# A change to a kernel

A Trainium2 kernel in raw Bass. Each change is traced through the code before it is run; then its result is given, and at the end why.

## The inputs

From the reference program:

~~~python
kernel_name = 'mk_conv_attn_hybrid_d2_conv_nchw512_r2_37b21f'
~~~

The reference program's inputs, by name, type and shape:

~~~text
x: float32 [16, 256, 32, 32]
L0_conv_Wq: float32 [32, 256]
L0_conv_bq: float32 [32]
L0_conv_Wk: float32 [32, 256]
L0_conv_bk: float32 [32]
L0_conv_Wv: float32 [32, 256]
L0_conv_bv: float32 [32]
L0_conv_Wo: float32 [256, 32]
L0_conv_bo: float32 [256]
L0_conv_gamma: float32 [1]
L1_attn_K1_w: float32 [256, 256]
L1_attn_K1_b: float32 [256]
L1_attn_Q1_w: float32 [256, 256]
L1_attn_K2_w: float32 [256, 256]
L1_attn_K2_b: float32 [256]
L1_attn_Q2_w: float32 [256, 256]
L1_attn_V_w: float32 [256, 256]
L1_attn_lambda_q1: float32 [8, 1]
L1_attn_lambda_k1: float32 [8, 1]
L1_attn_lambda_q2: float32 [8, 1]
L1_attn_lambda_k2: float32 [8, 1]
L1_attn_gn_w: float32 [256]
L1_attn_gn_b: float32 [256]
L1_attn_out_w: float32 [256, 256]
L1_attn_out_b: float32 [256]
L1_ffn_router: float32 [256, 8]
L1_ffn_shared_gate: float32 [256, 128]
L1_ffn_shared_up: float32 [256, 128]
L1_ffn_shared_down: float32 [128, 256]
L1_ffn_W_gate: float32 [8, 256, 128]
L1_ffn_W_up: float32 [8, 256, 128]
L1_ffn_W_down: float32 [8, 128, 256]
~~~

## The kernel

This version passes the check below. Parts that the changes do not touch are left out, as marked.

~~~python
from contextlib import ExitStack
import numpy as np
import concourse.bass as bass
from concourse import mybir
F32 = mybir.dt.float32
F32R = mybir.dt.float32r
ACT = mybir.ActivationFunctionType
ALU = mybir.AluOpType
AX = mybir.AxisListType
P = 128
B, C, N = 16, 256, 1024
CT = C // P
NT = N // P
HALF = 512
NH = N // HALF
CR = 32
NR = N // P
HEADS, HD = 8, 32
UNITS = 2 * HEADS
SCALE = float(HD) ** -0.5
E, HID = 8, 128
NE = E + 1
CQ = 256
AUX = 96
KS = AUX + 2
NST, NP, NS = 3, 4, 2
PAIRS = NT // 2
GROUPS = 2
def sum_groups(u):
    return ((0, 1, 2, 3), (4, 5, 6, 7)) if u < UNITS - 1 else ((0, 1, 2), (3, 4, 5))
def alone(u):
    return () if u < UNITS - 1 else (6, 7)
ONES = UNITS * GROUPS + 1
BY_DVE = ((UNITS - 2) * NT + 6, (UNITS - 2) * NT + 7)
ADDED = [u * NT + kt for u in range(UNITS - 1) for group in sum_groups(u) for kt in group[1:]
         if kt != sum_groups(u)[1][1] and u * NT + kt not in BY_DVE]
LAST_ADDED = list(BY_DVE) + [(UNITS - 1) * NT + kt for group in sum_groups(UNITS - 1) for kt in group[1:]]
LN_EPS = 1e-5
W_QK = 0
W_V = W_QK + 4 * CT * C
W_O = W_V + CT * C
W_R = W_O + CT * C
W_GU = W_R + CT * E
W_DOWN = W_GU + NE * 2 * CT * HID
W_SEL = W_DOWN + NE * C
W_SPLIT = W_SEL + E
F_QKV = 0
F_WO = F_QKV + CT * 3 * CR
F_ID = F_WO + C
F_BLK = F_ID + P
F_IDX = F_BLK + P
F_VEC = F_IDX + NT * E
(V_BVK, V_BO, V_GAM, V_K1B, V_K2B, V_GNW, V_GNB, V_OUTB, V_LAM, V_BQ) = (
    0, 1, 3, 4, 6, 8, 10, 12, 14, 46)
F_ALL = F_VEC + V_BQ + CR
def adds(tile):
    u, kt = divmod(tile, NT)
    if u == UNITS - 1 or tile in BY_DVE:
        return len(ADDED)
    upto = max([kt] + [group[1] for group in sum_groups(u) if kt == group[0]])
    return sum(at <= u * NT + upto for at in ADDED)
def last_adds(tile):
    u, kt = divmod(tile, NT)
    upto = max([kt] + [group[1] for group in sum_groups(u) if kt == group[0]])
    return sum(at <= u * NT + upto for at in LAST_ADDED)
def ones_after(u, pair):
    late = {3: ((u, 0),), 1: ((u - 1, 1),)}.get(pair, ())
    return [(v, g) for v, g in late if v >= 0]
AHEAD = NT + 4
VALUES_AT = ((-1,), (0, 1, 2), (3, 4), (5, 6))
FIRST_VALUES_AT = ((), (1, 2), (3, 4), (5, 6))
PROJ_BESIDE = ((5, 1), (5, 2), (5, 3), (6, 0), (6, 1), (6, 2), (6, 3), (7, 0))
TURN_AT = (2 * NT - AHEAD) // 2 - 1
BACK_BANK = (0, 1, 4, 5)
SPARE = (4, 7)
def ring_order():
    before = [("proj", 0), ("proj", 1), ("proj", 2), ("score", 0, 0)]
    before += [("score", 0, q) for q in range(1, NT)] + [("turn", 0)]
    before += [("score", *divmod(n, NT)) for n in range(NT, AHEAD)]
    beside = {}
    for u in range(UNITS):
        for pair in range(PAIRS):
            items = [("score", *divmod(n, NT)) for n in (u * NT + 2 * pair + AHEAD, u * NT + 2 * pair + 1 + AHEAD)
                     if n < UNITS * NT]
            if (u, pair) in PROJ_BESIDE:
                items.insert(1, ("part", *divmod(PROJ_BESIDE.index((u, pair)), 2), 1))
            if pair == TURN_AT and u + 1 < UNITS:
                items.append(("turn", u + 1))
            beside[u, pair] = items
    return before, beside
VALUES_BEHIND = {("score", 0, q): (q - 1,) for q in range(2, NT)}
VALUES_BEHIND["proj", 2] = (0,)
VALUES_BEHIND["score", 1, 1] = (7,)
VALUE_BANK = (6, 7, 4, 5)
BEFORE, BESIDE = ring_order()
RING = BEFORE + [item for place in sorted(BESIDE) for item in BESIDE[place]]
RING_AT = {item: n for n, item in enumerate(RING)}
TAIL = UNITS * NT - AHEAD
LAST_EVEN = (len(RING) - 1) // 2 * 2
def exp_bank(k):
    return 2 if k >= TAIL and k % 2 else 4
SLOT_USES = [len(range(s, UNITS, NST)) for s in range(NST)]
STACK_DMAS, AUX_DMAS = 5, 2
PROJ_STEPS = 16
DVE_STEPS = 128
RECIPS, HEAD_AT = 2, 7
FIRST_STEPS = 10
NORM_AT = (UNITS - 1, 1)
TOKENS_AT, RESIDUAL_AT = 7, 15
def build(nc, x, w_split, w_full, out):
    ctx = ExitStack()
    with ctx:
        def sb(name, shape, dt=F32):
            return ctx.enter_context(nc.sbuf_tensor(name, shape, dt))
        def sem(name):
            return ctx.enter_context(nc.semaphore(name))
        wh = sb("w_hi", [P, W_SPLIT], F32R)
        wl = sb("w_lo", [P, W_SEL], F32R)
        wf = sb("w_full", [P, F_ALL])
        ones = sb("ones", [P, CR])
        gbo = sb("gamma_bo", [P, CT])
        nlam = sb("minus_lambda", [P, HEADS])
        xin = sb("x_tile", [P, CT, N])
        res = sb("residual", [P, CT, N])
        xh = sb("act_hi", [P, CT, N], F32R)
        xl = sb("act_lo", [P, CT, N], F32R)
        stage = sb("stage", [P, 2, 4, N])
        stack = sb("stack", [P, NST, 2, N], F32R)
        probs = sb("probs", [P, NP, N])
        psums = sb("prob_sums", [P, NS, N])
        vt = sb("v_tokens", [P, NT, C])
        ocm = xin
        oh = sb("o_head", [P, 2, CQ])
        rec = sb("recip_sum", [P, CQ])
        nm = sb("minus_max", [P, 2, NT])
# ... lines 136 to 146 left out
        on_sb = flat[:, 0:CT * N].rearrange("p (t n) -> p t n", t=CT)
        raw_rest = probs[:, :, :].rearrange("p s n -> p (s n)")[:, 0:W_SPLIT - W_DOWN]
        free = probs[:, :, :].rearrange("p s n -> p (s n)")
        th = free[:, 0:2 * HALF].rearrange("p (s n) -> p s n", s=2)
        hid = free[:, 2 * HALF:4 * HALF].rearrange("p (s n) -> p s n", s=2)
        hh, hl = (stack[:, slot, 0, :].rearrange("p (s n) -> p s n", s=2) for slot in range(2))
        k2_part = probs[:, NP - 1, 0:HALF]
        gu = free[:, 4 * HALF:5 * HALF]
        guu = free[:, 5 * HALF:6 * HALF]
        comb_t = free[0:E, 6 * HALF:8 * HALF]
        comb_bc = [psums[:, n // 2, (n % 2) * HALF:(n % 2 + 1) * HALF] for n in range(4)]
        comb_bc += [flat[:, 6144 + n * HALF:6144 + (n + 1) * HALF] for n in range(4)]
        lrow = flat[:, 3072:3072 + N]
        last_out = flat[:, 3072:3072 + CT * HALF].rearrange("p (t n) -> p t n", t=CT)
        ps = ctx.enter_context(nc.psum_tensor("psum", [P, 8, HALF], F32))
        def wide(slot):
            return ps[:, 2 - 2 * slot:4 - 2 * slot, :]
        def ident():
            return wf[:, F_ID:F_ID + P]
        def vec(c, n=1, rows=P):
            return wf[0:rows, F_VEC + c:F_VEC + c + n]
        def conv_small(c):
            return small[0:CR, 32 + c:33 + c]
# ... lines 170 to 175 left out
        step = sem("dve_step")
# ... lines 177 to 188 left out
        aux_in = [sem(f"aux_in{s}") for s in range(NST)]
        st_full, p_ready, pv_done = sem("st_filled"), sem("probs_ready"), sem("pv_done")
        proj_half = sem("projection_half")
        sum_pool, sum_pair, sum_dve = sem("sum_by_pool"), sem("pair_sum_by_dve"), sem("sum_by_dve")
        ones_done = sem("ones_done")
        o_first, o_second, oh_ready = sem("o_first_ready"), sem("o_second_ready"), sem("o_head_ready")
        o_in = [sem(f"o_in{s}") for s in range(2)]
# ... lines 196 to 201 left out
        comb_rows = nc.dram_tensor("combine_rows_dram", (E, N), F32).ap()
# ... lines 203 to 210 left out
        def _(sp):
# ... lines 212 to 219 left out
            def load_keys(n):
                sp.wait_ge(vk_ready, n * NH + NH)
                sp.dma_start(kt_sb.rearrange("p r c -> p (r c)"), qvk_sb[2 * CR:3 * CR, :]
                             .rearrange("p (a n) -> p a n", a=4)).then_inc(kt_in, 16)
            load_keys(0)
            def batch(b, following):
                def load_stack(u):
# ... lines 227 to 233 left out
                    if u < 2:
                        sp.wait_ge(proj_hi, b * PROJ_STEPS + 4 * m + 2)
                        sp.dma_start(*q_parts[1]).then_inc(stack_in[s], 16)
                        sp.wait_ge(ring_free, b * len(RING) + RING_AT["proj", 2 * m] + 1)
                        sp.dma_start(*q_parts[0]).then_inc(stack_in[s], 16)
                        sp.wait_ge(proj_hi, b * PROJ_STEPS + 4 * m + 4)
                        for dst, src in k_parts[:2]:
                            sp.dma_start(dst, src).then_inc(stack_in[s], 16)
                        if m == 0:
                            sp.wait_ge(ring_free, b * len(RING) + RING_AT["proj", 1] + 1)
                        else:
                            sp.wait_ge(k2_low, b + 1)
# ... lines 246 to 248 left out
                    for t, parts in ((2 * m, q_parts), (2 * m + 1, k_parts)):
                        if u in (NT, NT + 1) and t == 2 * m + 1:
                            sp.wait_ge(ring_free, b * len(RING) + RING_AT["part", t, 1, 1] + 1)
                        elif u >= NST and t == 2 * m:
                            sp.wait_ge(st_full, b * 2 * UNITS * NT + (u - NST + 1) * 2 * NT)
                        for dst, src in parts:
                            sp.dma_start(dst, src).then_inc(stack_in[s], 16)
                def load_aux(u):
                    sp.wait_ge(ring_free, b * len(RING) + RING_AT["turn", u] + 1)
                    for part in range(2 if u else 1):
                        sp.dma_start(stack[AUX + part:AUX + part + 1, u % NST, 0, :].bitcast(F32)
                                     .rearrange("p (t n) -> p t n", t=NT),
                                     mrow[:, part, :].bitcast(F32)).then_inc(aux_in[u % NST], 16)
                def save_head(h):
                    sp.wait_ge(oh_ready, b * HEADS + h + 1)
                    for c in range(4 if h < HEADS - 1 else 2):
                        sp.dma_start(ocm[HD * (h % 4):HD * (h % 4) + HD, h // 4, c * CQ:(c + 1) * CQ],
                                     oh[HD * c:HD * c + HD, h % 2, :]).then_inc(o_in[h % 2], 16)
# ... lines 267 to 269 left out
                for u in range(UNITS):
# ... lines 271 to 274 left out
                    if u % 2 and u >= 3:
                        save_head((u - 3) // 2)
                save_head(HEADS - 1)
                for t in range(CT):
                    if t == 0:
# ... lines 280 to 284 left out
                def save_rows(half):
                    cols = slice(half * HALF, (half + 1) * HALF)
                    sp.wait_ge(cb_row, b * NH + half + 1)
                    sp.dma_start(comb_rows[:, cols], comb_t[:, cols]).then_inc(cb_out, 16)
# ... lines 289 to 310 left out
        def _(pool):
# ... lines 312 to 314 left out
            with pool.Fori(0, B) as b:
# ... lines 316 to 319 left out
                for u in range(UNITS - 1):
                    for g, group in enumerate(sum_groups(u)):
                        n = u * GROUPS + g
                        total = psums[:, n % NS, :]
                        for kt in group[1:]:
                            k = u * NT + kt
# ... lines 326 to 329 left out
                            pool.wait_ge(p_ready, b * 2 * UNITS * NT + 2 * k + 2)
                            if kt == group[1] and n >= NS:
                                pool.wait_ge(ones_done, b * ONES + n - NS + 1)
                            if kt > group[1]:
                                pool.wait_ge(sum_pool, b * len(ADDED) + adds(k) - 1)
                            first = probs[:, (k - 1) % NP, :] if kt == group[1] else total
                            nc.gpsimd.tensor_tensor(total, first, probs[:, k % NP, :], ALU.add).then_inc(sum_pool, 1)
        @block.scalar
        def _(act):
# ... lines 339 to 344 left out
            def conv_vk(n, half):
                act.wait_ge(vk_full, n * NH + half + 1)
                nc.scalar.activation(qvk_sb[:, half * HALF:(half + 1) * HALF], ps[0:3 * CR, 2 + half, :],
                                     ACT.Identity, bias=bqvk).then_inc(vk_ready, 1)
            def conv_exp(n):
                act.wait_ge(a_max, n + 1)
                nc.scalar.activation(at_sb[:, 0, :], ps[0:CR, SPARE[0], C:C + CR], ACT.Exp, bias=conv_small(0),
                                     accum_out=conv_small(1)).then_inc(a_exp, 1)
# ... lines 353 to 366 left out
            def copy_tokens(n, half):
                for k in range(2):
                    act.wait_ge(l_stat, n * 4 + 2 * half + k + 1)
                    nc.scalar.activation(xt[:, 4 * half + 2 * k:4 * half + 2 * k + 2, :],
                                         ps[:, SPARE[k], :].rearrange("p (t c) -> p t c", t=2),
                                         ACT.Copy).then_inc(l_copied, 1)
            def token_deviation(n):
                act.wait_ge(t_var, n * 2 + 1)
                nc.scalar.activation(small[:, 64:72], small[:, 56:64], ACT.Sqrt).then_inc(t_sd, 1)
            def normalise_tokens(n, half):
                act.wait_ge(t_rs, n * 2 + 1)
                act.wait_ge(l_copied, n * 4 + 4)
                for tt in range(4 * half, 4 * half + 4):
                    last = nc.scalar.activation(xt[:, tt, :], xt[:, tt, :], ACT.Identity,
                                                bias=small[:, 80 + tt:81 + tt], scale=small[:, 72 + tt:73 + tt])
                last.then_inc(l_norm, 1)
            def take_high(n, half):
                for k in range(2):
                    act.wait_ge(back_full, n * 8 + 2 * half + k + 1)
                    nc.scalar.activation(xh[:, k, half * HALF:(half + 1) * HALF], ps[:, SPARE[k], :],
                                         ACT.Copy).then_inc(back_hi, 1)
            def keep_residual(n, t):
                act.wait_ge(x_used, n * 4 + 4)
                nc.scalar.activation(res[:, t, :], xin[:, t, :], ACT.Copy).then_inc(res_in, 1)
# ... lines 391 to 399 left out
            with act.Fori(0, B) as b:
                def layer_norm():
                    for k in range(4):
                        act.wait_ge(back_full, b * 8 + 4 + k + 1)
                        cols = slice((k // 2) * HALF, (k // 2 + 1) * HALF)
                        nc.scalar.activation(xh[:, k % 2, cols], ps[:, BACK_BANK[k], :], ACT.Copy).then_inc(back_hi, 1)
                def take_projection(t, half, g, src):
                    dst = stage[:, 0, t, half * HALF:(half + 1) * HALF].bitcast(F32R)
                    if t % 2 == 0:
                        ins = nc.scalar.activation(dst, src, ACT.Copy, scale=SCALE)
                    else:
                        ins = nc.scalar.activation(dst, src, ACT.Identity, bias=vec((V_K1B, V_K2B)[t // 2] + g))
                    ins.then_inc(proj_hi, 1)
                def project(t):
                    for half in range(NH):
                        if half:
                            act.wait_ge(ring_full, b * len(RING) + RING_AT["proj", t] + 1)
                        else:
                            act.wait_ge(proj_half, b * 3 + t + 1)
                        take_projection(t, half, 0, wide(RING_AT["proj", t] % 2)[:, half, :])
                def project_part(t, half, g):
                    act.wait_ge(ring_full, b * len(RING) + RING_AT["part", t, half, g] + 1)
                    take_projection(t, half, g, wide(RING_AT["part", t, half, g] % 2)[:, 0, :])
                def copy_values(k):
                    act.wait_ge(v_full, b * 4 + k + 1)
                    nc.scalar.activation(vt[:, 2 * k:2 * k + 2, :],
                                         ps[:, VALUE_BANK[k], :].rearrange("p (t c) -> p t c", t=2),
                                         ACT.Copy).then_inc(v_ready, 1)
# ... lines 428 to 434 left out
                for k in range(3):
                    copy_values(k)
                act.wait_ge(ring_free, b * len(RING) + RING_AT["turn", 0] + 1)
                nc.scalar.dma_start(stack[AUX + 1:AUX + 2, 0, 0, :].bitcast(F32).rearrange("p (t n) -> p t n", t=NT),
                                    mrow[:, 1, :].bitcast(F32)).then_inc(aux_in[0], 16)
                copy_values(3)
                for u in range(UNITS):
                    for kt in range(NT):
                        k = u * NT + kt
                        for item in BESIDE[u, kt // 2] if kt % 2 else []:
                            if item[0] == "part":
                                if item[1:] == (0, 0, 1):
                                    for s in range(NST):
                                        done = len(range(s, 8, NST))
                                        act.wait_ge(stack_in[s], (b * SLOT_USES[s] + done) * STACK_DMAS * 16)
                                project_part(*item[1:])
                        if k >= NP:
                            act.wait_ge(pv_done, b * UNITS * NT + k - NP + 1)
                            if k == NP or adds(k - NP) > adds(k - NP - 1):
                                act.wait_ge(sum_pool, b * len(ADDED) + adds(k - NP))
                            if k >= NT and kt == 0:
                                act.wait_ge(sum_pair, b * (UNITS - 1) + u)
                            if k - NP >= BY_DVE[0]:
                                act.wait_ge(sum_dve, b * len(LAST_ADDED) + last_adds(k - NP))
                        if k == NP - 1:
                            act.wait_ge(k2_rest, b + 1)
                        for half in range(2):
                            act.wait_ge(st_full, b * 2 * UNITS * NT + 2 * k + half + 1)
                            nc.scalar.activation(probs[:, k % NP, half * HALF:(half + 1) * HALF],
                                                 ps[:, exp_bank(k) + half, :], ACT.Exp).then_inc(p_ready, 1)
                def norm_coefficients(t):
                    act.wait_ge(g_var, b * CT + t + 1)
                    nc.scalar.activation(small[:, 104 + t:105 + t], small[:, 102 + t:103 + t], ACT.Sqrt,
                                         bias=small[:, 111:112]).then_inc(g_sd, 1)
                    act.wait_ge(g_coef, b * CT + t + 1)
                def norm_heads(t, half, dst):
                    return nc.scalar.activation(dst[:, t, half * HALF:(half + 1) * HALF], ocm[:, t, half * HALF:(half + 1) * HALF],
                                                ACT.Identity, scale=small[:, 106 + t:107 + t], bias=small[:, 108 + t:109 + t])
                norm_coefficients(0)
                for s in range(2):
                    act.wait_ge(o_in[s], (b * (HEADS // 2) + HEADS // 4) * 4 * 16)
                for half in range(NH):
                    norm_heads(0, half, on_sb)
                    norm_heads(0, half, xh).then_inc(on_hi, 1)
                act.wait_ge(oh_ready, (b + 1) * HEADS)
                for c in (2, 3):
                    h = HEADS - 1
                    nc.scalar.dma_start(ocm[HD * (h % 4):HD * (h % 4) + HD, h // 4, c * CQ:(c + 1) * CQ],
                                        oh[HD * c:HD * c + HD, h % 2, :]).then_inc(o_in[h % 2], 16)
                norm_coefficients(1)
                for s in range(2):
                    act.wait_ge(o_in[s], (b + 1) * (HEADS // 2) * 4 * 16)
                norm_heads(1, 0, on_sb).then_inc(on_first, 1)
                norm_heads(1, 1, xh).then_inc(on_hi, 1)
# ... lines 489 to 498 left out
                def hidden_hi(i):
                    act.wait_ge(f_hid, b * NH * NE + i + 1)
                    if i >= 2:
                        act.wait_ge(f_down, b * NH * NE + i - 1)
                    nc.scalar.activation(hh[:, i % 2, :], hid[:, i % 2, :], ACT.Copy).then_inc(f_hi, 1)
# ... lines 504 to 540 left out
        def _(dve):
# ... lines 542 to 560 left out
            def conv_q(n):
                dve.wait_ge(q_full, n + 1)
                v.tensor_copy(qt_sb, ps[:, SPARE[0], 0:NR * CR].rearrange("p (r c) -> p r c", r=NR)).then_inc(q_ready, 1)
            def conv_max(n):
                dve.wait_ge(a_full, n + 1)
                v.tensor_reduce(conv_small(0), ps[0:CR, SPARE[0], C:C + CR], AX.X, ALU.max, negate=True).then_inc(a_max, 1)
            def conv_probs(n):
                dve.wait_ge(a_exp, n + 1)
                v.reciprocal(conv_small(2), conv_small(1)).then_inc(a_rec, 1)
                dve.wait_ge(a_rec, n + 1)
                v.tensor_scalar(at_sb[:, 1:5, :], at_sb[:, 0:1, :].broadcast_to([CR, 4, CR]), conv_small(2),
                                None, ALU.mult).then_inc(a_ready, 1)
            def conv_wo(n):
                dve.wait_ge(a2_full, n + 1)
                v.tensor_scalar(a2_sb, ps[CR:2 * CR, SPARE[1], 0:C], wf[CR:2 * CR, F_VEC + V_GAM:F_VEC + V_GAM + 1], None, ALU.mult).then_inc(a2_ready, 1)
            def residual(n, half):
                cols = slice(half * HALF, (half + 1) * HALF)
                for t in range(CT):
                    k = CT * half + t
                    dve.wait_ge(c_full, n * 4 + 1 + k)
                    v.scalar_tensor_tensor(xin[:, t, cols], ps[:, SPARE[t], :], gbo[:, t:t + 1], xin[:, t, cols],
                                           ALU.add, ALU.add).then_inc(x_used, 1)
# ... lines 583 to 589 left out
            def link_from(base, ins):
                taken[0] += 1
                ins.then_inc(step, 1)
                dve.wait_ge(step, base + taken[0])
# ... lines 594 to 603 left out
            def statistics(n, base):
                for k in range(4):
                    dve.wait_ge(t_full, n * 8 + 4 + k + 1)
                    for tt in (2 * k, 2 * k + 1):
                        v.bn_stats(small[:, 112 + 6 * (tt % 8):118 + 6 * (tt % 8)],
                                   ps[:, 4 + (k + 2) % 4, (tt % 2) * C:(tt % 2 + 1) * C]).then_inc(step, 1)
                        taken[0] += 1
                variance(base)
# ... lines 612 to 623 left out
            def deviation(n, i, base):
                dve.wait_ge(t_sd, n * 2 + i + 1)
                link_from(base, v.reciprocal(small[:, 72:80], small[:, 64:72]))
                v.scalar_tensor_tensor(small[:, 80:88], small[:, 40:48], -0.5, small[:, 72:80],
                                       ALU.mult, ALU.mult).then_inc(t_rs, 1)
            def normalise(n, base):
                deviation(n, 1, base)
                dve.wait_ge(t_rs, n * 2 + 2)
                for k in (1, 3):
                    for tt in (2 * k, 2 * k + 1):
                        last = v.tensor_scalar(xt[:, tt, :], ps[:, 4 + (k + 2) % 4, (tt % 2) * C:(tt % 2 + 1) * C],
                                               small[:, 72 + tt:73 + tt], small[:, 80 + tt:81 + tt],
                                               ALU.mult, ALU.add)
                    last.then_inc(n_dve, 1)
            def take_low(n, half):
                for k in range(2):
                    cols = slice(half * HALF, (half + 1) * HALF)
                    dve.wait_ge(back_hi, n * 8 + 2 * half + k + 1)
                    v.tensor_tensor(xl[:, k, cols], ps[:, SPARE[k], :], xh[:, k, cols], ALU.subtract).then_inc(back_lo, 1)
            for half in range(NH):
                token_statistics(0, half)
            dve.wait_ge(l_stat, 4)
            variance(0)
            deviation(0, 0, 0)
            for half in range(NH):
                take_low(0, half)
            assert taken[0] == FIRST_STEPS, taken[0]
            with dve.Fori(0, B) as b:
                taken[0] = 0
                base = b * DVE_STEPS + FIRST_STEPS
                def link(ins):
                    link_from(base, ins)
                def layer_norm():
                    for k in range(4):
                        cols = slice((k // 2) * HALF, (k // 2 + 1) * HALF)
                        dve.wait_ge(back_hi, b * 8 + 4 + k + 1)
                        v.tensor_tensor(xl[:, k % 2, cols], ps[:, BACK_BANK[k], :], xh[:, k % 2, cols],
                                        ALU.subtract).then_inc(back_lo, 1)
                def ring_step(item):
                    n = RING_AT[item]
                    if item[0] != "proj":
                        dve.wait_ge(ring_full, b * len(RING) + n + 1)
                    flat_in = wide(n % 2).rearrange("p h n -> p (h n)")
                    if item[0] in ("proj", "part"):
                        t = item[1]
                        pieces = [(half, half, 0) for half in range(NH)] if item[0] == "proj" else [(item[2], 0, item[3])]
                        for half, at, g in pieces:
                            cols = slice(half * HALF, (half + 1) * HALF)
                            dve.wait_ge(proj_hi, b * PROJ_STEPS + 8 * g + 2 * t + half + 1)
                            dst, hi = stage[:, 1, t, cols].bitcast(F32R), stage[:, 0, t, cols]
                            bias = vec((V_K1B, V_K2B)[t // 2] + g)
                            last = v.scalar_tensor_tensor(dst, wide(n % 2)[:, at, :], SCALE if t % 2 == 0 else bias, hi,
                                                          ALU.mult if t % 2 == 0 else ALU.add, ALU.subtract)
                        last.then_inc(ring_free, 1)
                    elif item[0] == "score":
                        _, u, q = item
                        v.tensor_reduce(nm[:, u % 2, q:q + 1], flat_in, AX.X, ALU.max,
                                        negate=True).then_inc(ring_free, 1)
                    else:
                        u = item[1]
                        if u:
                            s = (u - 1) % NST
                            dve.wait_ge(aux_in[s], (b * SLOT_USES[s] + (u - 1) // NST + 1) * AUX_DMAS * 16)
                        rows = wide(n % 2)[0:NT, 0, 0:P]
                        link(v.tensor_copy(mrow[:, 0, :], rows))
                        v.tensor_tensor(mrow[:, 1, :], rows, mrow[:, 0, :],
                                        ALU.subtract).then_inc(ring_free, 1)
                def sum_recips(u, part):
                    if part == 0:
                        dve.wait_ge(ones_done, b * ONES + (u + 1) * GROUPS + u // (UNITS - 1))
                        if u:
                            dve.wait_ge(oh_ready if u % 2 == 0 else o_first, b * HEADS + (u + 1) // 2)
                    cols = slice(part * CQ // RECIPS, (part + 1) * CQ // RECIPS)
                    taken[0] += 1
                    v.reciprocal(rec[:, cols], ps[:, 6 + u % 2, CQ + cols.start:CQ + cols.stop]).then_inc(step, 1)
                def head_out(u):
                    h, bank = u // 2, 6 + u % 2
                    dve.wait_ge(step, base + taken[0])
                    if u % 2 == 0:
                        if h >= 2:
                            dve.wait_ge(o_in[h % 2], (b * (HEADS // 2) + h // 2) * 4 * 16)
                        v.tensor_tensor(oh[:, h % 2, :], ps[:, bank, 0:CQ], rec[:, :], ALU.mult).then_inc(o_first, 1)
                    else:
                        v.scalar_tensor_tensor(ps[:, bank, 0:CQ], ps[:, bank, 0:CQ], nlam[:, h:h + 1], rec[:, :],
                                               ALU.mult, ALU.mult).then_inc(o_second, 1)
                        dve.wait_ge(o_second, b * HEADS + h + 1)
                        v.tensor_tensor(oh[:, h % 2, :], ps[:, bank, 0:CQ], oh[:, h % 2, :],
                                        ALU.add).then_inc(oh_ready, 1)
                def head_statistics(h):
                    dve.wait_ge(oh_ready, b * HEADS + h + 1)
                    v.bn_stats(small[:, 112 + 6 * h:118 + 6 * h], oh[:, h % 2, :]).then_inc(step, 1)
                    taken[0] += 1
                def norm_sums(t):
                    dve.wait_ge(step, base + taken[0])
                    means = small[:, 113 + 24 * t:135 + 24 * t:3]
                    v.tensor_copy(small[:, 0:8], means).then_inc(step, 1)
                    taken[0] += 1
                    link(v.tensor_tensor(small[:, 40:48], means, means, ALU.mult))
                    link(v.scalar_tensor_tensor(small[:, 8:16], small[:, 114 + 24 * t:136 + 24 * t:3], 2.0 / CQ, small[:, 40:48],
                                                ALU.mult, ALU.add))
                    v.tensor_reduce(small[:, 88 + 4 * t:92 + 4 * t], small[:, 0:16].rearrange("p (a n) -> p a n", n=4), AX.X,
                                    ALU.add).then_inc(g_stat, 1)
                def norm_variance(t):
                    dve.wait_ge(g_full, b * CT + t + 1)
                    groups = ps[:, 4 * t, 0:4].rearrange("p (a s) -> p a s", s=2)
                    for side in range(2):
                        rows = slice(64 * side, 64 * side + 64)
                        v.tensor_copy(small[rows, 96 + 2 * t:98 + 2 * t], groups[rows, :, side]).then_inc(step, 1)
                        taken[0] += 1
                    dve.wait_ge(step, base + taken[0])
                    mean, square = small[:, 96 + 2 * t:97 + 2 * t], small[:, 97 + 2 * t:98 + 2 * t]
                    v.scalar_tensor_tensor(small[:, 102 + t:103 + t], mean, mean, square, ALU.mult, ALU.subtract,
                                           reverse1=True).then_inc(g_var, 1)
                def norm_rest(t):
                    scale, mean = small[:, 106 + t:107 + t], small[:, 96 + 2 * t:97 + 2 * t]
                    dve.wait_ge(g_sd, b * CT + t + 1)
                    link(v.reciprocal(scale, small[:, 104 + t:105 + t]))
                    link(v.tensor_tensor(scale, scale, vec(V_GNW + t), ALU.mult))
                    v.scalar_tensor_tensor(small[:, 108 + t:109 + t], mean, scale, vec(V_GNB + t), ALU.mult, ALU.subtract,
                                           reverse1=True).then_inc(g_coef, 1)
                    dve.wait_ge(g_coef, b * CT + t + 1)
                def norm_low(t, half):
                    cols = slice(half * HALF, (half + 1) * HALF)
                    if (t, half) == (1, 0):
                        dve.wait_ge(on_first, b + 1)
                    else:
                        dve.wait_ge(on_hi, b * 3 + NH * t + half + 1 - t)
                    v.tensor_tensor(xl[:, t, cols], on_sb[:, t, cols], xh[:, t, cols],
                                    ALU.subtract).then_inc(on_lo, 1)
                def pair_sum(u):
                    n, k = u * GROUPS + 1, u * NT + sum_groups(u)[1][1]
                    dve.wait_ge(p_ready, b * 2 * UNITS * NT + 2 * k + 2)
                    if u:
                        dve.wait_ge(ones_done, b * ONES + u * GROUPS)
                    v.tensor_tensor(psums[:, n % NS, :], probs[:, (k - 1) % NP, :], probs[:, k % NP, :],
                                    ALU.add).then_inc(sum_pair, 1)
                def ahead_of_score(u, kt):
                    if u and kt == 4:
                        sum_recips(u - 1, 1)
                def beside_score(u, kt):
                    if u % 2 and u >= 3 and kt == 1:
                        head_statistics((u - 3) // 2)
                    if u and kt == 3:
                        sum_recips(u - 1, 0)
                    if u < UNITS - 1 and kt == 5:
                        pair_sum(u)
                    if u == UNITS - 2 and kt == 5:
                        norm_sums(0)
                    if u == UNITS - 2 and kt == 6:
                        last_sum(u, 1, 6)
                    if u == UNITS - 1 and kt == NT - 2:
                        last_sum(u, 1, 5)
                    if u and kt == HEAD_AT:
                        head_out(u - 1)
                    if u == UNITS - 2 and kt == 7:
                        last_sum(u, 1, 7)
                def last_sum(u, g, kt):
                    group = sum_groups(u)[g]
                    n, k = u * GROUPS + g, u * NT + kt
                    total = psums[:, n % NS, :]
                    dve.wait_ge(p_ready, b * 2 * UNITS * NT + 2 * k + 2)
                    if u < UNITS - 1 and kt == group[2]:
                        dve.wait_ge(sum_pair, b * (UNITS - 1) + UNITS - 1)
                    elif kt == group[1]:
                        dve.wait_ge(ones_done, b * ONES + n - NS + 1)
                    else:
                        dve.wait_ge(sum_dve, b * len(LAST_ADDED) + last_adds(k) - 1)
                    first = probs[:, (k - 1) % NP, :] if kt == group[1] else total
                    v.tensor_tensor(total, first, probs[:, k % NP, :], ALU.add).then_inc(sum_dve, 1)
                def k2_low_part():
                    dve.wait_ge(proj_hi, b * PROJ_STEPS + 7)
                    v.scalar_tensor_tensor(stage[:, 1, 3, 0:HALF].bitcast(F32R), ps[:, 4, :], vec(V_K2B),
                                           stage[:, 0, 3, 0:HALF], ALU.add, ALU.subtract).then_inc(k2_low, 1)
                for item in BEFORE:
                    ring_step(item)
                    if item == ("proj", 2):
                        k2_low_part()
                for u in range(UNITS):
                    for pair in range(PAIRS):
                        kt = 2 * pair
                        for item in BESIDE[u, pair]:
                            if item[0] == "score":
                                ahead_of_score(u, kt)
                            ring_step(item)
                            if item[0] == "score":
                                beside_score(u, kt)
                                kt += 1
                        for at in range(kt, 2 * pair + 2):
                            ahead_of_score(u, at)
                            beside_score(u, at)
                        if u == UNITS - 1:
                            for g, at in (((0, 1),), ((0, 2),), ((1, 4),), ())[pair]:
                                last_sum(u, g, at)
                norm_variance(0)
                sum_recips(UNITS - 1, 0)
                norm_rest(0)
                sum_recips(UNITS - 1, 1)
                head_out(UNITS - 1)
                head_statistics(HEADS - 1)
                norm_sums(1)
                norm_low(0, 0)
                norm_variance(1)
                norm_rest(1)
                for s in range(2):
                    dve.wait_ge(o_in[s], (b + 1) * (HEADS // 2) * 4 * 16)
                def norm_by_dve(half, dst):
                    cols = slice(half * HALF, (half + 1) * HALF)
                    return v.tensor_scalar(dst[:, 1, cols], ocm[:, 1, cols], small[:, 107:108],
                                           small[:, 109:110], ALU.mult, ALU.add)
# ... lines 833 to 844 left out
                def r3(i):
                    return route[:, i, :].rearrange("p (t e) -> p t e", t=NT)
                def wide8(col):
                    return small[:, col:col + NT].unsqueeze(2).broadcast_to([P, NT, E])
# ... lines 849 to 872 left out
                def hidden_lo(i):
                    dve.wait_ge(f_hi, b * NH * NE + i + 1)
                    v.tensor_tensor(hl[:, i % 2, :], hid[:, i % 2, :], hh[:, i % 2, :], ALU.subtract).then_inc(f_lo, 1)
                def sum_out(half):
                    dve.wait_ge(f_down, b * NH * NE + (half + 1) * NE)
                    for t in range(CT):
                        cols = slice(half * HALF, (half + 1) * HALF)
                        onto = last_out[:, t, :] if half else res[:, t, cols]
                        v.tensor_tensor(onto, ps[:, t, :], onto, ALU.add).then_inc(f_out, 1)
# ... lines 882 to 935 left out
        def _(pe):
# ... lines 937 to 951 left out
            def conv_q(n):
                qr = qvk_sb[0:CR, :].rearrange("p (m r) -> p r m", r=NR)
                for r in range(NR):
                    last = nc.tensor.transpose(ps[:, SPARE[0], r * CR:(r + 1) * CR], qr[:, r, :],
                                               wf[0:CR, F_ID:F_ID + CR])
                last.then_inc(q_full, 1)
            def conv_vk(n):
                for kt in range(CT):
                    pe.wait_ge(x_in[kt], n * 16 + 16)
                    for half in range(NH):
                        last = mm(ps[0:3 * CR, 2 + half, :], wqvk[:, kt, :],
                                  xin[:, kt, half * HALF:(half + 1) * HALF], start=(kt == 0), stop=(kt == CT - 1))
                        if kt == CT - 1:
                            last.then_inc(vk_full, 1)
            def conv_scores(n):
                pe.wait_ge(q_ready, n + 1)
                pe.wait_ge(kt_in, n * 16 + 16)
                for r in range(NR):
                    last = mm(ps[0:CR, SPARE[0], C:C + CR], qt_sb[:, r, :], kt_sb[:, r, :], start=(r == 0), stop=(r == NR - 1))
                last.then_inc(a_full, 1)
            def conv_wo(n):
                pe.wait_ge(a_ready, n + 1)
                mm(ps[:, SPARE[1], 0:C], at_sb[:, 1:5, :].rearrange("p a c -> p (a c)"), wf[0:CR, F_WO:F_WO + C],
                   start=True, stop=True).then_inc(a2_full, 1)
            def conv_last(n, half):
                for t in range(CT):
                    if half:
                        pe.wait_ge(x_used, n * 4 + t + 1)
                    elif t == 0:
                        pe.wait_ge(a2_ready, n + 1)
                    mm(ps[:, SPARE[t], :], a2_sb[:, t * P:(t + 1) * P],
                       qvk_sb[CR:2 * CR, half * HALF:(half + 1) * HALF], start=True, stop=True).then_inc(c_full, 1)
# ... lines 984 to 1004 left out
            def first_projection(n, half):
                pe.wait_ge(back_lo, n * 8 + 2 * half + 2)
                return split_mm(wide(0)[:, half, :], W_QK, (C, P), slice(half * HALF, (half + 1) * HALF))
            conv_vk(0)
            pe.wait_ge(vk_ready, NH)
            conv_q(0)
            conv_scores(0)
            conv_wo(0)
            for half in range(NH):
                conv_last(0, half)
            for half in range(NH):
                first_tokens(0, half)
            for half in range(NH):
                first_back(0, half)
            first_projection(0, 0).then_inc(proj_half, 1)
            def tokens(n):
                for tt in range(NT):
                    if tt % 4 == 0:
                        pe.wait_ge(y1_act, n * 3 + (1, 3)[tt // 4])
                        pe.wait_ge(y1_dve, n + 1)
                    for ct in range(CT):
                        last = nc.tensor.transpose(ps[:, 4 + (tt // 2 + 2) % 4, (tt % 2) * C + ct * P:(tt % 2) * C + ct * P + P],
                                                   res[:, ct, tt * P:(tt + 1) * P], ident())
                    if tt % 2:
                        last.then_inc(t_full, 1)
            def norm_groups(b, t):
                pe.wait_ge(g_stat, b * CT + t + 1)
                mm(ps[:, 4 * t, 0:4], wf[:, F_BLK:F_BLK + P], small[:, 88 + 4 * t:92 + 4 * t],
                   start=True, stop=True).then_inc(g_full, 1)
            def attention(b):
                def ring_step(item):
                    n = RING_AT[item]
                    if n >= 2:
                        pe.wait_ge(ring_free, b * len(RING) + n - 1)
                    slot = wide(n % 2)
                    if item[0] == "proj":
                        t = item[1]
                        if item[1] == 0:
                            last = first_projection(b, 1)
                        if item[1] == 1:
                            pe.wait_ge(f_out, b * NH * CT + CT)
                        for half in range(NH) if item[1] else ():
                            last = split_mm(slot[:, half, :], W_QK + t * CT * C, (C, P),
                                            slice(half * HALF, (half + 1) * HALF))
                            if half == 0:
                                last.then_inc(proj_half, 1)
                    elif item[0] == "part":
                        _, t, half, g = item
                        last = split_mm(slot[:, 0, :], W_QK + t * CT * C + g * P, (C, P),
                                        slice(half * HALF, (half + 1) * HALF))
                    elif item[0] == "score":
                        _, u, q = item
                        s = u % NST
                        if q == 0:
                            pe.wait_ge(stack_in[s], (b * SLOT_USES[s] + u // NST + 1) * STACK_DMAS * 16)
                        for half in range(NH):
                            last = mm(slot[:, half, :], stack[0:AUX, s, 0, q * P:(q + 1) * P],
                                      stack[0:AUX, s, 1, half * HALF:(half + 1) * HALF], start=True, stop=True)
                    else:
                        u = item[1]
                        pe.wait_ge(ring_free, b * len(RING) + RING_AT["score", u, NT - 1] + 1)
                        last = nc.tensor.transpose(slot[0:NT, 0, 0:P], nm[:, u % 2, :], ident())
                    last.then_inc(ring_full, 1)
                def weighted(u, kt):
                    h, k, bank = u // 2, u * NT + kt, 6 + u % 2
                    pe.wait_ge(p_ready, b * 2 * UNITS * NT + 2 * k + 2)
                    if kt == 0 and u >= 2:
                        pe.wait_ge(oh_ready if u % 2 else o_first, b * HEADS + u // 2)
                    if kt in alone(u):
                        own = ones_mm(u, probs[:, k % NP, :], False)
                        if kt == NT - 1:
                            own.then_inc(ones_done, 1)
                    for c in range(4):
                        last = mm(ps[HD * c:HD * c + HD, bank, 0:CQ], vt[:, kt, HD * h:HD * h + HD],
                                  probs[:, k % NP, c * CQ:(c + 1) * CQ], start=(kt == 0),
                                  stop=(kt == NT - 1), skip_group_check=True)
                    last.then_inc(pv_done, 1)
                def ones_mm(u, tile, last):
                    for c in range(4):
                        ins = mm(ps[HD * c:HD * c + HD, 6 + u % 2, CQ:2 * CQ], ones[:, :],
                                 tile[:, c * CQ:(c + 1) * CQ], start=False, stop=last, skip_group_check=True)
                    return ins
                def add_up(u, g):
                    last = u * NT + sum_groups(u)[g][-1]
                    if last in LAST_ADDED:
                        pe.wait_ge(sum_dve, b * len(LAST_ADDED) + last_adds(last))
                    else:
                        pe.wait_ge(sum_pool, b * len(ADDED) + adds(last))
                    ones_mm(u, psums[:, (u * GROUPS + g) % NS, :], g == len(sum_groups(u)) - 1).then_inc(ones_done, 1)
                def values(tt):
                    if tt in (4, 6):
                        pe.wait_ge(k2_low if tt == 4 else k2_raw, b + 1)
                    n = 0
                    for kt in range(CT):
                        for xx, wt in ((xh, wh), (xh, wl), (xl, wh)):
                            last = mm(ps[:, VALUE_BANK[tt // 2], (tt % 2) * C:(tt % 2 + 1) * C], xx[:, kt, tt * P:(tt + 1) * P],
                                      wt[:, W_V + kt * C:W_V + (kt + 1) * C], start=(n == 0), stop=(n == 5))
                            n += 1
                    if tt % 2:
                        last.then_inc(v_full, 1)
                for item in BEFORE:
                    ring_step(item)
                    if item in (("proj", 2), ("score", 0, 1)):
                        half = int(item[0] == "score")
                        split_mm(ps[:, 4 + half, :], W_QK + 3 * CT * C, (C, P),
                                 slice(half * HALF, (half + 1) * HALF)).then_inc(k2_full, 1)
                    for tt in VALUES_BEHIND.get(item, ()):
                        values(tt)
                pe.wait_ge(v_ready, b * 4 + 4)
                for u in range(UNITS):
                    s = u % NST
                    pe.wait_ge(aux_in[s], (b * SLOT_USES[s] + u // NST + 1) * AUX_DMAS * 16)
                    for pair in range(PAIRS):
                        for kt in (2 * pair, 2 * pair + 1):
                            k = u * NT + kt
                            if k == 2:
                                ring_step(BESIDE[u, pair][0])
                            for half in range(NH):
                                if k == TAIL + 1:
                                    pe.wait_ge(ring_free, b * len(RING) + LAST_EVEN + 1)
                                elif k > TAIL:
                                    pe.wait_ge(p_ready, b * 2 * UNITS * NT + 2 * k + half - 3)
                                elif k >= 1:
                                    pe.wait_ge(p_ready, b * 2 * UNITS * NT + 2 * k + half - 1)
                                mm(ps[:, exp_bank(k) + half, :], stack[0:KS, s, 1, kt * P:(kt + 1) * P],
                                   stack[0:KS, s, 0, half * HALF:(half + 1) * HALF], start=True,
                                   stop=True).then_inc(st_full, 1)
                            if k == 2:
                                weighted(0, 0)
                            for item in BESIDE[u, pair][slice(int(k == 2), 2) if kt % 2 == 0 else slice(2, None)]:
                                if item[0] != "turn":
                                    ring_step(item)
                        if (u, pair) == NORM_AT:
                            norm_groups(b, 0)
                        if pair == 1:
                            for late in ones_after(u, pair):
                                add_up(*late)
                        for at in VALUES_AT[pair] if u else FIRST_VALUES_AT[pair]:
                            weighted(*divmod(u * NT + at, NT))
                        if pair == 3:
                            for late in ones_after(u, pair):
                                add_up(*late)
                        for item in BESIDE[u, pair]:
                            if item[0] == "turn":
                                ring_step(item)
                weighted(UNITS - 1, NT - 1)
                add_up(UNITS - 1, 1)
            def behind_attention(b):
                def layer_norm():
                    tokens(b)
                    pe.wait_ge(y1_act, b * 3 + 3)
                    conv_vk(b + 1)
                    for k in range(4):
                        if k % 2 == 0:
                            pe.wait_ge(n_act, b * 2 + k // 2 + 1)
                            pe.wait_ge(n_dve, b * 2 + k // 2 + 1)
                        for q in range(4):
                            tt = 4 * (k // 2) + q
                            last = nc.tensor.transpose(ps[:, BACK_BANK[k], q * P:(q + 1) * P],
                                                       xt[:, tt, (k % 2) * P:(k % 2 + 1) * P], ident())
                        last.then_inc(back_full, 1)
                def project_out(kt, half, low):
                    if low:
                        pe.wait_ge(on_lo, b * NH * CT + NH * kt + half + 1)
                    elif (kt, half) == (1, 0):
                        pe.wait_ge(on_hi_dve, b + 1)
                    else:
                        pe.wait_ge(on_hi, b * 3 + NH * kt + half + 1 - kt)
                    cols = slice(half * HALF, (half + 1) * HALF)
                    for k in (2 * half, 2 * half + 1):
                        w = W_O + kt * C + (k % 2) * P
                        for n, (wt, xx) in enumerate(((wh, xl),) if low else ((wh, xh), (wl, xh))):
                            last = mm(ps[:, k, :], wt[:, w:w + P], xx[:, kt, cols],
                                      start=False, stop=(kt == CT - 1 and low))
                        if kt == CT - 1 and low:
                            last.then_inc(y1_full, 1)
                pe.wait_ge(res_in, b * CT + CT)
                pe.wait_ge(g_var, b * CT + 1)
                for k in range(4):
                    mm(ps[:, k, :], ident(), res[:, k % 2, k // 2 * HALF:(k // 2 + 1) * HALF], start=True, stop=False)
                project_out(0, 0, False)
                norm_groups(b, 1)
                project_out(0, 1, False)
                project_out(0, 0, True)
                project_out(1, 0, False)
                project_out(0, 1, True)
                project_out(1, 0, True)
                project_out(1, 1, False)
                project_out(1, 1, True)
                layer_norm()
                for half in range(NH):
                    pe.wait_ge(back_lo, b * 8 + 4 + 2 * half + 2)
                    split_mm(ps[:, 6 + half, :], W_R, (E, P), slice(half * HALF, (half + 1) * HALF)).then_inc(r_full, 1)
                def turn_logits():
                    pe.wait_ge(r_rows, b * NH + NH)
                    nc.tensor.transpose(ps[:, 7, 0:P], lrow[:, 0:P], ident())
                    for tt in range(1, NT):
                        last = nc.tensor.transpose(ps[:, 7, tt * E:(tt + 1) * E], lrow[0:E, tt * P:(tt + 1) * P],
                                                   wf[0:E, F_ID:F_ID + E])
                    last.then_inc(r_full, 1)
                def down(i):
                    half, e = divmod(i, NE)
                    if i == 0:
                        pe.wait_ge(cb_row, b * NH + NH)
                    pe.wait_ge(f_lo, b * NH * NE + i + 1)
                    if e == 0 and half:
                        pe.wait_ge(f_out, b * NH * CT + CT + 1)
                    for t in range(CT):
                        if e == 0 and half and t:
                            pe.wait_ge(f_out, b * NH * CT + 2 * CT)
                        col = W_DOWN + e * C + t * P
                        for n, (wt, hx) in enumerate(((wh, hh), (wl, hh), (wh, hl))):
# ... lines 1217 to 1263 left out
def kernel(**inputs):
# ... lines 1265 to 1267 left out
    def by_rows(w):
        return w.reshape(CT, P, -1).transpose(1, 0, 2).reshape(P, -1)
    def spread(vec):
        return np.broadcast_to(vec.reshape(1, -1), (P, vec.size))
    def column(vec):
        return vec.reshape(-1, P).T
    def pad(w):
        return np.concatenate([w, np.zeros((P - w.shape[0], w.shape[1]), np.float32)])
# ... lines 1276 to 1289 left out
    idx = np.tile(E - np.arange(E, dtype=np.float32), (P, NT))
# ... lines 1291 to 1297 left out
    arrays = {"x_dram": np.ascontiguousarray(a["x"].reshape(B, C, N)), "w_split_dram": w_split,
              "w_full_dram": w_full}
    nc = bacc.Bacc("TRN2", target_bir_lowering=False, num_devices=1)
    args = [nc.dram_tensor(k, w.shape, mybir.dt.from_np(w.dtype), kind="ExternalInput").ap()
            for k, w in arrays.items()]
    out = nc.dram_tensor("y_dram", (B, C, N), F32, kind="ExternalOutput").ap()
# ... lines 1304 to 1307 left out
~~~

## The check

Each version is built for the chip and then run in the instruction-level simulator with its race detector on. The run must end, and the outputs must be finite and agree with the reference within bounds. A version can fail by a data race, a semaphore race, a deadlock, NaN or inf, wrong values, a read of memory that it has not written, or a refusal by the build. The simulator fills memory that was never written with NaN and refuses most reads of bytes that still belong to an earlier tile. The race detector takes semaphore waits and drains, with what follows from them, as order. Queue order serves between TensorE's matmuls and transposes, except in the row-tile case below; on another engine it does not order a compute instruction's write after an earlier compute instruction's read, whatever the distance. It also counts as data races, when nothing orders them, two engines on one PSUM bank and 32-partition quadrant, reads included; two matmuls from different row tiles of one tiling mode into one bank and quadrant; and two Pool instructions in which different Q7 cores both read or both write the same 16 partitions, the cores being counted from each operand's start partition. A wait on an engine's compute instruction covers its earlier compute instructions. Most reads of SBUF or PSUM bytes last written under another tensor's name are refused, padding included.

## Change 1, to the kernel above

~~~diff
--- before.py
+++ after.py
@@ -67,7 +67,7 @@
     late = {3: ((u, 0),), 1: ((u - 1, 1),)}.get(pair, ())
     return [(v, g) for v, g in late if v >= 0]
 AHEAD = NT + 4
-VALUES_AT = ((-1,), (0, 1, 2), (3, 4), (5, 6))
+VALUES_AT = ((-2, -1), (0, 1), (2, 3), (4, 5))
 FIRST_VALUES_AT = ((), (1, 2), (3, 4), (5, 6))
 PROJ_BESIDE = ((5, 1), (5, 2), (5, 3), (6, 0), (6, 1), (6, 2), (6, 3), (7, 0))
 TURN_AT = (2 * NT - AHEAD) // 2 - 1
@@ -698,6 +698,8 @@
                     v.reciprocal(rec[:, cols], ps[:, 6 + u % 2, CQ + cols.start:CQ + cols.stop]).then_inc(step, 1)
                 def head_out(u):
                     h, bank = u // 2, 6 + u % 2
+                    if u == UNITS - 1:
+                        dve.wait_ge(pv_done, (b + 1) * UNITS * NT)
                     dve.wait_ge(step, base + taken[0])
                     if u % 2 == 0:
                         if h >= 2:
@@ -1071,7 +1073,7 @@
                     if kt == 0 and u >= 2:
                         pe.wait_ge(oh_ready if u % 2 else o_first, b * HEADS + u // 2)
                     if kt in alone(u):
-                        own = ones_mm(u, probs[:, k % NP, :], False)
+                        own = ones_mm(u, probs[:, k % NP, :], kt == NT - 1)
                         if kt == NT - 1:
                             own.then_inc(ones_done, 1)
                     for c in range(4):
@@ -1090,7 +1092,8 @@
                         pe.wait_ge(sum_dve, b * len(LAST_ADDED) + last_adds(last))
                     else:
                         pe.wait_ge(sum_pool, b * len(ADDED) + adds(last))
-                    ones_mm(u, psums[:, (u * GROUPS + g) % NS, :], g == len(sum_groups(u)) - 1).then_inc(ones_done, 1)
+                    ones_mm(u, psums[:, (u * GROUPS + g) % NS, :],
+                            u < UNITS - 1 and g == len(sum_groups(u)) - 1).then_inc(ones_done, 1)
                 def values(tt):
                     if tt in (4, 6):
                         pe.wait_ge(k2_low if tt == 4 else k2_raw, b + 1)
@@ -1147,8 +1150,8 @@
                         for item in BESIDE[u, pair]:
                             if item[0] == "turn":
                                 ring_step(item)
+                add_up(UNITS - 1, 1)
                 weighted(UNITS - 1, NT - 1)
-                add_up(UNITS - 1, 1)
             def behind_attention(b):
                 def layer_norm():
                     tokens(b)
~~~

### Trace

1. Hunks in order.
   - `VALUES_AT` becomes `((-2, -1), (0, 1), (2, 3), (4, 5))`. It sets when `weighted` reads probs slots and increments `pv_done`; `FIRST_VALUES_AT` is not altered.
   - `head_out(15)` gains a DVE wait on `pv_done >= (b+1)*128`.
   - `ones_mm` in `weighted` gets stop true at kt 7 of unit 15 (bank 7, columns 256:512).
   - `add_up(15, 1)` gets stop false.
   - `add_up(15, 1)` moves in front of `weighted(15, 7)`. Both increment `ones_done`.

2. Which tiles does `weighted` visit? Unit 0: tile 0 at `k == 2`, then 1,2 / 3,4 / 5,6, so seven calls. Unit 1, pair 0: `divmod(8-2, 8)` gives (0,6), then (0,7). Tile (0,6) runs twice. A middle unit, say 5: (4,6), (4,7), then (5,0) to (5,5). Unit 15 ends at (15,5), and the tail calls only (15,7). Tile (15,6) never runs. Calls: 7 + 15*8 + 1 = 128, so the total matches the new wait.

3. Effect on values: the second (0,6) has `start=False`, so by the Trainium skill's page on PSUM it adds where the written bits are set. Head 0's numerator counts tile 6 twice, while its sum of probabilities does not. Unit 15 lacks both the product and the lone ones matmul of tile 6. These are finite but wrong attention values, visible only when outputs are compared.

4. Does the extra `pv_done` count let ACT overwrite probs early? From the second (0,6) on, the count runs one ahead. Exp k = 11 waits for `pv_done >= 8`, which (0,6) again supplies, while (0,7) still reads slot 3. However, ACT also waits `st_full` for k = 11. That matmul is issued in pair 1, after (0,7) in pair 0, and TensorE matmuls complete in order. In general the score of 2p or 2p+1 follows `weighted` of 2p-3, which covers k-4. Exp 10 likewise follows the repeated read of slot 2. Closed by `act.wait_ge(st_full, ...)`.

5. Can the later calls deadlock? Score 8u+1 needs exp 8u, which needs count 8u-3; by the end of unit u-1 at least 8u-2 calls are issued. Score 5 of a unit needs exp 4, which needs tile 0, issued in pair 1. At the end, exp 127 needs 124 calls; 125 are issued before pair 3's own. `LAST_ADDED` is 118, 119, 121, 122, 124, 125; `last_adds(123)` is 5, met by `last_sum(15, 1, 4)` after pair 2. That one waits for `ones_done` 30, from `add_up(14, 1)` in pair 1. The moved `add_up(15, 1)` needs `sum_dve` 6, from `last_sum(15, 1, 5)` at kt 6, whose p_ready is for tile 125. No cycle shows.

6. Middle heads: `sum_recips(u-1, 0)` waits for `ones_done` 2u, whose last increment is `add_up(u-1, 1)` in pair 1, after (u-1,7). All writes to that bank precede it, and the bank is next started by unit u+1 behind `o_first` or `oh_ready`.

7. The last head, b = 0. PE order is now: `add_up(15, 1)` (`ones_done` 32), then inside `weighted(15, 7)` four ones matmuls, the last with `own.then_inc(ones_done, 1)` (33), then four value matmuls into `ps[HD * c:HD * c + HD, bank, 0:CQ]`, bank 7, quadrants 0 to 3, then `pv_done`.
   DVE: `sum_recips(15, 0)` waits `ones_done >= 16*2 + 1 = 33` and `o_first >= 8`, then runs `v.reciprocal(rec[:, cols], ps[:, 6 + u % 2, CQ + cols.start:...])`: bank 7, columns 256:384, all partitions.

8. Does anything hold that reciprocal behind the value matmuls? The new `pv_done` wait stands in `head_out(15)`, which runs after both `sum_recips` calls. `norm_variance(0)` waits `g_full` from pair 1 of unit 15, and `norm_rest(0)` waits `g_sd`; neither follows tile 7's value matmuls. The increment to 33 covers only earlier PE instructions. In the old order, 33 came from `add_up`, after those matmuls; the move takes that cover away. Different columns do not help: the Trainium skill's PSUM page says TensorE writes and VectorE reads collide per bank and quadrant, even at disjoint columns.

9. The stop-flag hunks: the written bits depend on the first-matmul flag, and the last-matmul flag has no effect on hardware. Nothing else fails there. The unseen lines of `batch` do not touch this DVE-to-PE order.

10. Weighing: the wrong tile list is certain but would be noticed only at comparison. The unordered bank 7 access occurs in the first batch, on no schedule closed by a wait. The forecast is a data race on the PSUM bank between the last value matmuls and the reciprocal in `sum_recips(15, 0)`.

Verdict before the run: it fails with a data race (chance of passing: 2 in 100).

### Result

The version failed with a data race.

~~~text
PsumBankConflict: PSUM bank conflict (core 0): DVE READ(psum) and the earlier PE WRITE(psum) both use PSUM bank 7, partitions 0-31, and nothing orders them: the earlier instruction is PE instruction #1371 and engine DVE is only synchronized with PE instructions through #1370.
Prior Instruction I-7292 :  PE Matmult out=[dt.float32@psum_set+3584:[[4096, 32], [1, 256]]] in=[dt.float32@probs_set+3072:[[4096, 128], [1, 256]], dt.float32@v_tokens_set+2016:[[2048, 128], [1, 32]]] start_tensor_calc=False stop_tensor_calc=True tile_size=(128, 32) tile_position=(0, 0) 
Current Instruction I-4663 : DVE Reciprocal wait:S[o_first_ready]>=R[DVE_tmp_4660] out=[dt.float32@recip_sum_set:[[256, 128], [1, 128]]] in=[dt.float32@psum_set+3840:[[4096, 128], [1, 128]]]  update:S[dve_step]++1
~~~

## Trying a fix

Steps 7 and 8 found it: PE #1371 is the first value matmul of tile (15,7), and `ones_done` 33 covers only #1370. The bank 7 reciprocal needs the `pv_done` wait in front of it. The step 2 tile list needs mending too.

~~~diff
--- before.py
+++ after.py
@@ -69,5 +69,5 @@
 AHEAD = NT + 4
 VALUES_AT = ((-2, -1), (0, 1), (2, 3), (4, 5))
-FIRST_VALUES_AT = ((), (1, 2), (3, 4), (5, 6))
+FIRST_VALUES_AT = ((), (1,), (2, 3), (4, 5))
 PROJ_BESIDE = ((5, 1), (5, 2), (5, 3), (6, 0), (6, 1), (6, 2), (6, 3), (7, 0))
 TURN_AT = (2 * NT - AHEAD) // 2 - 1
@@ -692,4 +692,6 @@
                     if part == 0:
                         dve.wait_ge(ones_done, b * ONES + (u + 1) * GROUPS + u // (UNITS - 1))
+                        if u == UNITS - 1:
+                            dve.wait_ge(pv_done, (b + 1) * UNITS * NT)
                         if u:
                             dve.wait_ge(oh_ready if u % 2 == 0 else o_first, b * HEADS + (u + 1) // 2)
@@ -699,6 +701,4 @@
                 def head_out(u):
                     h, bank = u // 2, 6 + u % 2
-                    if u == UNITS - 1:
-                        dve.wait_ge(pv_done, (b + 1) * UNITS * NT)
                     dve.wait_ge(step, base + taken[0])
                     if u % 2 == 0:
@@ -1152,4 +1152,5 @@
                                 ring_step(item)
                 add_up(UNITS - 1, 1)
+                weighted(UNITS - 1, NT - 2)
                 weighted(UNITS - 1, NT - 1)
             def behind_attention(b):
~~~

`pv_done` 128 per batch now precedes both reciprocals of unit 15, so every write to bank 7 is covered. Unit 0 visits tiles 0 to 5, later units start with the two owed, and the tail takes (15,6) and (15,7): 128 distinct tiles in order. Exp 127 needs only tile (15,3), issued in pair 2, so no cycle shows. The remaining risk is an unprinted wait tied to the old tile order. Chance of passing: 88 in 100.

The patched version passed the check.

The pass confirms that the patched order leaves no race, deadlock or wrong value that the check sees; it was not run on a chip. The patch cures both faults and keeps the early `add_up`. The reciprocals of unit 15 wait again for the last value matmuls, as they did before the change, and so does `norm_rest(0)`, which stands behind the first reciprocal in the DVE queue though it does not touch bank 7. No run tested the tile-list hunks alone. "Exp 127 needs only tile (15,3)" is too narrow: `act.wait_ge(sum_dve, ...)` also asks for `last_adds(123)` = 5.

## Why change 1 failed

The rule is bank by quadrant, not address: the check states it, and the Trainium skill's PSUM page says a TensorE write and a VectorE read that overlap there raise `PSUM_COLLISION` and mostly corrupt the read, even at disjoint columns. A chip would therefore be harmed whenever the two overlap (not run). Before the change, `add_up(UNITS - 1, 1)` made the last `ones_done` increment behind the value matmuls, and that order protected the reciprocal.

The trace in hindsight. Steps 7 and 8 decided it.

Two statements of step 5 are too wide: past `TAIL` = 116, score 117 waits for `ring_free`, and later scores wait for `2 * k + half - 3`, so score 121 needs exp 119, not exp 120, and score 125 needs exp 123. Those waits ask for an earlier exp and the change does not touch the ring wait, so the finding of no cycle is not upset.

The second fault of steps 2 and 3, tile (0,6) taken twice and (15,6) never, stood in the failing version, but that run stopped before any comparison. The patched version does not have it: unit 0 ends at tile 5, unit 1 takes (0,6) and (0,7), and the tail takes (15,6) and (15,7), again 128 calls. It passed with the shifted `VALUES_AT` kept.

To carry over. When two PE calls that raise one semaphore are swapped, find which instruction now makes the last increment and list the matmuls issued after it into the PSUM bank and quadrants that the waiting engine reads. A wait added further down the reader's queue does not cover that earlier read.
